# A change to a kernel

A Trainium2 kernel in Tile for eight cores. Each change is traced through the code before it is run; then its result is given, and at the end why.

## The inputs

From the reference program:

~~~python
kernel_name = 'mk_adj_resnorm_d2_adj_r2_957858'
~~~

The reference program's inputs, by name, type and shape, before any split over the cores:

~~~text
x: bfloat16 [16, 512, 512]
adj: bfloat16 [16, 512, 512]
L0_gnn_router_w: bfloat16 [512, 4]
L0_gnn_router_b: bfloat16 [4]
L0_gnn_expert_w: bfloat16 [4, 512, 512]
L0_gnn_bn_gamma: bfloat16 [4, 512]
L0_gnn_bn_beta: bfloat16 [4, 512]
L1_gnn_Wq: bfloat16 [512, 512]
L1_gnn_Wk: bfloat16 [512, 512]
L1_gnn_Wv: bfloat16 [512, 512]
L1_gnn_Wo: bfloat16 [512, 512]
~~~

## The kernel

This version passes the check below.

~~~python
import contextlib
from collections import deque
import numpy as np
import concourse.bass as bass
from concourse import mybir
from concourse.kernels.custom_comms.operand import get_peer_info
from concourse.libnrt import ArmIdentity
F32 = mybir.dt.float32
BF16 = mybir.dt.bfloat16
I32 = mybir.dt.int32
AF = mybir.ActivationFunctionType
ALU = mybir.AluOpType
AX = mybir.AxisListType
PE = mybir.EngineType.PE
POOL = mybir.EngineType.Pool
ACT = mybir.EngineType.Activation
DVE = mybir.EngineType.DVE
SP = mybir.EngineType.SP
NB = 2
N = 512
D = 512
T = 4
NE = 4
NH = 16
HD = 32
BN_EPS = 1e-5
LN_EPS = 1e-5
GROUPS = [list(range(8))]
def input_shard_spec():
    return {
        "x": (("core_a", "core_b", "hbm"), None, None),
        "adj": (("core_a", "core_b", "hbm"), None, None),
    }
def kernel(tc, ins, outs):
    nc = tc.nc
    x, adj, out = ins["x"], ins["adj"], outs[0]
    pid = nc.sync.partition_id()
    ident_np = np.eye(128, dtype=np.float32)
    sel_np = np.zeros((128, 16), np.float32)
    for p in range(128):
        sel_np[p, p % 8] = 1.0
    sel_np[0:8, 8] = 1.0
    sel_np[8:16, 9] = 1.0
    sel_np[:, 10:14] = np.arange(4)[None, :]
    ident_d = nc.inline_tensor(ident_np, "ident_f32")
    sel_d = nc.inline_tensor(sel_np, "sel_f32")
    pa_of = {}
    for k in range(128):
        a = ArmIdentity(k, n=128)
        pa_of[a.logical] = a.pa
    with contextlib.ExitStack() as st:
        cp = st.enter_context(tc.sbuf_pool(name="const", bufs=1))
        wp = st.enter_context(tc.sbuf_pool(name="work", bufs=1))
        pp = st.enter_context(tc.sbuf_pool(name="probs", bufs=2))
        sp = st.enter_context(tc.sbuf_pool(name="small", bufs=2))
        ps = st.enter_context(tc.psum_pool(name="ps", bufs=5))
        po = st.enter_context(tc.psum_pool(name="po", bufs=2))
        pf = st.enter_context(tc.psum_pool(name="pf", bufs=1))
        def bank(dt=F32):
            return ps.tile([128, 512 if dt == F32 else 1024], dt, name="s", tag="s")
        def olbank(dt=F32):
            return po.tile([128, 512 if dt == F32 else 1024], dt, name="ol", tag="ol")
        def fbank():
            return pf.tile([128, 512], F32, name="f", tag="f")
        st.enter_context(tc.manual_schedule(engines={PE, ACT, DVE, SP}))
        nc.scalar.preload_act_table_set("natural_log_exp_and_others")
        xn = [wp.tile([128, T, D], BF16, name=f"xn{b}", tag=f"A{b}") for b in range(NB)]
        an = [wp.tile([128, T, N], BF16, name=f"an{b}", tag=f"B{b}") for b in range(NB)]
        identf = cp.tile([128, 128], F32, name="identf")
        self32 = cp.tile([128, 16], F32, name="self32")
        rwb = cp.tile([128, T, NE], BF16, name="rwb")
        rbb = cp.tile([128, NE], BF16, name="rbb")
        gb = cp.tile([32, 128], BF16, name="gb")
        wraw = {}
        def load_w(w):
            wraw[w] = wp.tile([128, T, D], BF16, name=f"raw{w}", tag=f"R{w}")
            nc.sync.dma_start(out=wraw[w][:], in_=ins[f"L1_gnn_{w}"][:, :].rearrange("(t p) h -> p t h", p=128))
        nc.scalar.dma_start(out=identf[:], in_=ident_d[:, :])
        for b in range(NB):
            xv = x[b].rearrange("(t p) d -> p t d", p=128)
            av_ = adj[b].rearrange("(t p) m -> p t m", p=128)
            if b == 0:
                for i in range(2):
                    nc.sync.dma_start(out=xn[b][:, 2 * i : 2 * i + 2, :], in_=xv[:, 2 * i : 2 * i + 2, :])
                for i in range(2):
                    nc.sync.dma_start(out=an[b][:, 2 * i : 2 * i + 2, :], in_=av_[:, 2 * i : 2 * i + 2, :])
            else:
                nc.sync.dma_start(out=xn[b][:], in_=xv)
                nc.sync.dma_start(out=an[b][:], in_=av_)
        for w in ("Wq", "Wk"):
            load_w(w)
        nc.scalar.dma_start(out=rwb[:], in_=ins["L0_gnn_router_w"][:, :].rearrange("(t p) e -> p t e", p=128))
        nc.scalar.dma_start(out=rbb[:], in_=ins["L0_gnn_router_b"][:].partition_broadcast(128))
        nc.gpsimd.dma_start(out=self32[:], in_=sel_d[:, :])
        nc.gpsimd.dma_start(out=gb[0:16, :], in_=ins["L0_gnn_bn_gamma"][:, :].rearrange("e (t k) -> (e t) k", k=128))
        nc.gpsimd.dma_start(out=gb[16:32, :], in_=ins["L0_gnn_bn_beta"][:, :].rearrange("e (t k) -> (e t) k", k=128))
        warm = cp.tile([128, 512], BF16, name="warm")
        nc.vector.memset(warm[:], 0.0)
        def warm_pe(n):
            w = olbank()
            for _ in range(n):
                nc.tensor.matmul(w[:], lhsT=warm[:, 0:128], rhs=warm[:], start=True, stop=True)
        warm_pe(9)
        ones_f = cp.tile([128, 128], F32, name="ones_f")
        nc.vector.memset(ones_f[:], 1.0)
        ones32 = cp.tile([128, 32], BF16, name="ones32")
        nc.vector.memset(ones32[:], 1.0)
        eps = cp.tile([128, 1], F32, name="eps")
        nc.vector.memset(eps[:], LN_EPS)
        identb = cp.tile([128, 128], BF16, name="identb")
        nc.vector.tensor_copy(identb[:], identf[:])
        rwf = cp.tile([128, T, NE], F32, name="rwf")
        nc.vector.tensor_copy(rwf[:], rwb[:])
        def rsqrt_eps(dst, src):
            nc.scalar.activation(dst, src, AF.Ln, bias=eps[:])
            nc.scalar.activation(dst, dst, AF.Exp, scale=-0.5)
        xT = [wp.tile([128, T, N], BF16, name=f"xT{b}", tag=f"X{b}") for b in range(NB)]
        aT = [wp.tile([128, T, N], BF16, name=f"aT{b}", tag=f"D{b}") for b in range(NB)]
        eT = [wp.tile([128, T, N], BF16, name=f"eT{b}") for b in range(NB)]
        oT = [wp.tile([128, T, N], F32, name=f"oT{b}", tag=f"Z{b}") for b in range(NB)]
        tT = [wp.tile([128, T, N], BF16, name=f"tT{b}", tag=f"F{b}") for b in range(NB)]
        wsel = [wp.tile([128, T, D], BF16, name=f"wsel{b}", tag=f"C{b}") for b in range(NB)]
        ST = cp.tile([128, NB, T, 2], F32, name="ST")
        xs = cp.tile([128, NB, T], F32, name="xs")
        sc = cp.tile([1, NB, NE], F32, name="sc")
        oh1 = cp.tile([1, NB, NE], F32, name="oh1")
        oh = cp.tile([128, NB, NE], F32, name="oh")
        idx = cp.tile([1, NB], I32, name="idx")
        iota = self32[:, 10:14]
        def transpose4(src, outs_, t_outer):
            order = [(t, h) for t in range(T) for h in range(T)] if t_outer else [(t, h) for h in range(T) for t in range(T)]
            for t, h in order:
                nc.tensor.transpose(
                    outs_[h][:, t * 128 : (t + 1) * 128], src[:, t, h * 128 : (h + 1) * 128], identb[:]
                )
        def x_transpose(b):
            tps = [bank(BF16) for _ in range(T)]
            transpose4(xn[b], tps, b == 0)
            for h in range(T):
                nc.scalar.activation(xT[b][:, h, :], tps[h][:, 0:512], AF.Copy, accum_out=xs[:, b, h : h + 1])
        def adj_transpose(b):
            tps = [bank(BF16), olbank(BF16), olbank(BF16), bank(BF16)]
            transpose4(an[b], tps, b == 0)
            for m in range(T):
                nc.vector.tensor_copy(aT[b][:, m, :], tps[m][:, 0:512])
        def route(b):
            spm = fbank()
            for h in range(T):
                nc.tensor.matmul(
                    spm[0:1, 0:NE], lhsT=xs[:, b, h : h + 1], rhs=rwf[:, h, :], start=h == 0, stop=h == T - 1,
                )
            nc.vector.scalar_tensor_tensor(
                sc[:, b, :], spm[0:1, 0:NE], 1.0 / N, rbb[0:1, :], op0=ALU.mult, op1=ALU.add
            )
            mx = sp.tile([1, 1], F32, name="mx")
            nc.vector.tensor_reduce(mx[:], sc[:, b, :], axis=AX.X, op=ALU.max)
            pen = sp.tile([1, NE], F32, name="pen")
            nc.vector.tensor_scalar(pen[:], sc[:, b, :], mx[:], 4.0, op0=ALU.is_lt, op1=ALU.mult)
            nc.vector.tensor_tensor(pen[:], pen[:], iota[0:1, :], op=ALU.add)
            mi = sp.tile([1, 1], F32, name="mi")
            nc.vector.tensor_reduce(mi[:], pen[:], axis=AX.X, op=ALU.min)
            nc.vector.tensor_scalar_min(mi[:], mi[:], 3.0)
            nc.vector.tensor_copy(idx[:, b : b + 1], mi[:])
            nc.vector.tensor_scalar(oh1[:, b, :], iota[0:1, :], mi[:], None, op0=ALU.is_equal)
            ev = nc.sync.value_load(idx[0:1, b : b + 1], min_val=0, max_val=NE - 1)
            nc.sync.dma_start(
                out=wsel[b][:],
                in_=ins["L0_gnn_expert_w"][bass.ds(ev, 1), :, :].rearrange("e (t p) k -> p (e t) k", p=128),
            )
        def agg(b, extra_dve=None):
            for h in range(T):
                tps = bank()
                for m in range(T):
                    nc.tensor.matmul(
                        tps[:], lhsT=xn[b][:, m, h * 128 : (h + 1) * 128], rhs=aT[b][:, m, :],
                        start=m == 0, stop=m == T - 1,
                    )
                nc.vector.tensor_copy(tT[b][:, h, :], tps[:])
                if extra_dve:
                    extra_dve(h)
        def expert(b, extra_act=None, extra_dve=None):
            for k in range(T):
                ops = bank()
                for h in range(T):
                    nc.tensor.matmul(
                        ops[:], lhsT=wsel[b][:, h, k * 128 : (k + 1) * 128], rhs=tT[b][:, h, :],
                        start=h == 0, stop=h == T - 1,
                    )
                nc.scalar.activation(oT[b][:, k, :], ops[:], AF.Copy)
                bs = sp.tile([128, 6], F32, name="bs")
                nc.vector.bn_stats(bs[:], ops[:])
                nc.vector.bn_aggr(ST[:, b, k, :], bs[:])
                if extra_act:
                    extra_act(k)
                if extra_dve:
                    extra_dve(k)
        rsw = {w: cp.tile([128, T], F32, name=f"rs{w}") for w in ("Wq", "Wk", "Wv")}
        def row_mean(w, t):
            junk = sp.tile([128, D], BF16, name="junk")
            nc.scalar.activation(junk[:], wraw[w][:, t, :], AF.Copy, scale=1.0 / D, accum_out=rsw[w][:, t : t + 1])
        def center(w, t):
            nc.vector.tensor_scalar(wraw[w][:, t, :], wraw[w][:, t, :], rsw[w][:, t : t + 1], None, op0=ALU.subtract)
        x_transpose(0)
        adj_transpose(0)
        route(0)
        for t in range(T):
            row_mean("Wq", t)
        agg(0)
        x_transpose(1)
        adj_transpose(1)
        route(1)
        for w in ("Wv", "Wo"):
            load_w(w)
        ohp = fbank()
        nc.tensor.matmul(
            ohp[:, 0 : NB * NE], lhsT=ones_f[0:1, :], rhs=oh1[:].rearrange("p b e -> p (b e)"), start=True, stop=True
        )
        nc.vector.tensor_copy(oh[:].rearrange("p b e -> p (b e)"), ohp[:, 0 : NB * NE])
        ohs = cp.tile([16, NE], F32, name="ohs")
        nc.vector.tensor_scalar(ohs[:], oh[0:16, 0, :], self32[0:16, 8:9], None, op0=ALU.mult)
        nc.vector.scalar_tensor_tensor(ohs[:], oh[0:16, 1, :], self32[0:16, 9:10], ohs[:], op0=ALU.mult, op1=ALU.add)
        oha = cp.tile([128, NE], F32, name="oha")
        with tc.collective(replica_groups=GROUPS, shared_outs=[oha[:]], sems=1) as cc:
            (recv,) = cc.sems
            inc = cc.remote_dma_broadcast_einops(oha[:], ohs[:], remote_sem=recv, repeat="R p f -> S (R p) f")
            cc.wait_inc(recv, inc, acquire=[oha[:]])
        expert(0, extra_act=lambda k: row_mean("Wk", k))
        for t in range(T):
            row_mean("Wv", t)
        nc.scalar.activation(eT[0][:, 0:2], aT[0][:, 0:2], AF.Exp, scale=2.0)
        agg(1, extra_dve=lambda h: center("Wq", h))
        match = cp.tile([128, NB], F32, name="match")
        mtmp = cp.tile([128, NB, NE], F32, name="mtmp")
        nc.vector.tensor_tensor(
            mtmp[:], oh[:], oha[:].unsqueeze(1).to_broadcast([128, NB, NE]), op=ALU.mult
        )
        nc.vector.tensor_reduce(match[:], mtmp[:], axis=AX.X, op=ALU.add)
        expert(1, extra_dve=lambda k: center("Wk", k) if k < 3 else None)
        wT = {w: wp.tile([128, T, D], BF16, name=f"wT{w}") for w in ("Wq", "Wk", "Wv", "Wo")}
        def transpose_w(w, act=(1, 3), tiles=range(T)):
            for h in tiles:
                tp = bank(BF16)
                for t in range(T):
                    nc.tensor.transpose(tp[:, t * 128 : (t + 1) * 128], wraw[w][:, t, h * 128 : (h + 1) * 128], identb[:])
                if h in act:
                    nc.scalar.activation(wT[w][:, h, :], tp[:, 0:512], AF.Copy)
                else:
                    nc.vector.tensor_copy(wT[w][:, h, :], tp[:, 0:512])
        transpose_w("Wo", act=range(T))
        cps = olbank()
        nc.tensor.matmul(cps[:, 0:NB], lhsT=ones_f[:], rhs=match[:], start=True, stop=True)
        gps = olbank(BF16)
        nc.tensor.transpose(gps[:, 0:32], gb[:], identb[0:32, 0:32])
        transpose_w("Wq", act=(0, 1), tiles=range(2))
        nc.scalar.activation(eT[0][:, 2:4], aT[0][:, 2:4], AF.Exp, scale=2.0)
        nc.scalar.activation(eT[1][:, 2:4], aT[1][:, 2:4], AF.Exp, scale=2.0)
        sq = cp.tile([128, NB, T], F32, name="sq")
        nc.vector.tensor_tensor(sq[:], ST[:, :, :, 0], ST[:, :, :, 0], op=ALU.mult)
        nc.vector.tensor_tensor(ST[:, :, :, 1], ST[:, :, :, 1], sq[:], op=ALU.add)
        sps = fbank()
        nc.tensor.transpose(sps[0:16, 0:128], ST[:].rearrange("p b t s -> p (b t s)"), identf[:])
        stm = cp.tile([16, 128], F32, name="stm")
        nc.vector.tensor_copy(stm[:], sps[0:16, 0:128])
        sta = cp.tile([128, 128], F32, name="sta")
        with tc.collective(replica_groups=GROUPS, shared_outs=[sta[:]], sems=1) as cc:
            (recv,) = cc.sems
            inc = cc.remote_dma_broadcast_einops(sta[:], stm[:], remote_sem=recv, repeat="R p f -> S (R p) f")
            cc.wait_inc(recv, inc, acquire=[sta[:]])
        cnt = cp.tile([128, NB], F32, name="cnt")
        rcnt = cp.tile([128, NB], F32, name="rcnt")
        nc.vector.tensor_scalar(cnt[:], cps[:, 0:NB], 0.125, 1.0 / N, op0=ALU.mult, op1=ALU.max)
        nc.vector.reciprocal(rcnt[:], cnt[:])
        nc.vector.tensor_tensor(match[:], match[:], rcnt[:], op=ALU.mult)
        selm = cp.tile([128, NB, 8], F32, name="selm")
        nc.vector.tensor_tensor(
            selm[:], match[:].unsqueeze(2).to_broadcast([128, NB, 8]),
            self32[:, 0:8].unsqueeze(1).to_broadcast([128, NB, 8]), op=ALU.mult,
        )
        gbT = cp.tile([128, 2, NE, T], F32, name="gbT")
        nc.vector.tensor_copy(gbT[:], gps[:, 0:32].rearrange("p (a e t) -> p a e t", a=2, e=NE))
        gsel = cp.tile([128, 2, NB, T], F32, name="gsel")
        for b in range(NB):
            gtmp = sp.tile([128, 2, T, NE], F32, name="gtmp")
            nc.vector.tensor_tensor(
                gtmp[:],
                gbT[:].rearrange("p a e t -> p a t e"),
                oh[:, b, :].unsqueeze(1).unsqueeze(1).to_broadcast([128, 2, T, NE]),
                op=ALU.mult,
            )
            nc.vector.tensor_reduce(gsel[:, :, b, :], gtmp[:], axis=AX.X, op=ALU.add)
        center("Wk", 3)
        for t in range(T):
            center("Wv", t)
        transpose_w("Wq", tiles=(2, 3))
        transpose_w("Wk")
        transpose_w("Wv")
        warm_pe(2)
        pst = fbank()
        nc.tensor.matmul(pst[:, 0:16], lhsT=sta[:], rhs=selm[:].rearrange("p b c -> p (b c)"), start=True, stop=True)
        mv = pst[:, 0:16].rearrange("p (b t s) -> p b t s", b=NB, s=2)
        m2 = cp.tile([128, NB, T], F32, name="m2")
        mean = cp.tile([128, NB, T], F32, name="mean")
        nc.vector.tensor_copy(mean[:], mv[:, :, :, 0])
        nc.vector.tensor_tensor(m2[:], mean[:], mean[:], op=ALU.mult)
        nc.vector.tensor_tensor(m2[:], mv[:, :, :, 1], m2[:], op=ALU.subtract)
        av = cp.tile([128, NB, T], F32, name="av")
        bv = cp.tile([128, NB, T], F32, name="bv")
        rsqrt_eps(av[:], m2[:])
        nc.vector.tensor_tensor(av[:], av[:], gsel[:, 0], op=ALU.mult)
        nc.vector.tensor_tensor(bv[:], mean[:], av[:], op=ALU.mult)
        nc.vector.tensor_tensor(bv[:], gsel[:, 1], bv[:], op=ALU.subtract)
        warm_pe(7)
        chunks = [(0, 0, 2), (0, 2, 2), (1, 0, 2), (1, 2, 1), (1, 3, 1)]
        G = [wp.tile([128, 7, nt, D], BF16, name=f"G{i}") for i, (_, _, nt) in enumerate(chunks)]
        ob = [wp.tile([128, T, D], BF16, name=f"ob{b}", tag=["RWv", "RWo"][b]) for b in range(NB)]
        oTn = [wp.tile([128, T, N], BF16, name=f"oTn{b}", tag=["RWq", "RWk"][b]) for b in range(NB)]
        zT = [wp.tile([128, T, N], BF16, name=f"zT{b}", tag=f"F{b}") for b in range(NB)]
        zs = [wp.tile([128, T, N], BF16, name=f"zs{b}", tag=f"C{b}") for b in range(NB)]
        qT = [wp.tile([128, T, N], BF16, name=f"qT{b}", tag=f"A{b}") for b in range(NB)]
        kT = [wp.tile([128, T, N], BF16, name=f"kT{b}", tag=f"B{b}") for b in range(NB)]
        V = [wp.tile([128, T, D], BF16, name=f"V{b}", tag=f"D{b}") for b in range(NB)]
        rstd = [cp.tile([128, T], F32, name=f"rstd{b}") for b in range(NB)]
        rbc = [wp.tile([128, N], F32, name=f"rbc{b}") for b in range(NB)]
        zq = {}
        ys = {}
        def y_tile(b, k):
            y = ys[b, k] = sp.tile([128, N], BF16, name="y", bufs=4)
            nc.scalar.activation(y[:], oT[b][:, k, :], AF.Relu, scale=av[:, b, k : k + 1], bias=bv[:, b, k : k + 1])
        def z_tile(b, k, eng):
            if k == 0:
                zq[b] = wp.tile([128, T, N], BF16, name=f"zq{b}", tag="zq")
            nc.vector.tensor_tensor(zT[b][:, k, :], ys.pop((b, k))[:], xT[b][:, k, :], op=ALU.add)
            eng.tensor_tensor(zq[b][:, k, :], zT[b][:, k, :], zT[b][:, k, :], op=ALU.mult)
        def stats_mm(b, f, ks=range(T)):
            for k in ks:
                for t in range(T):
                    for i, src in enumerate((zT[b], zq[b])):
                        nc.tensor.matmul(
                            f[:, 2 * t + i : 2 * t + i + 1], lhsT=src[:, k, t * 128 : (t + 1) * 128],
                            rhs=ones32[:, 0:1], start=k == 0 and t == 0 and i == 0,
                            stop=k == T - 1 and t == T - 1 and i == 1,
                        )
        mzs, vzs = {}, {}
        def stats_dve(b, f):
            mz = mzs[b] = cp.tile([128, T, 2], F32, name=f"mz{b}")
            nc.vector.tensor_scalar(mz[:].rearrange("p t i -> p (t i)"), f[:, 0 : 2 * T], 1.0 / D, None, op0=ALU.mult)
            vz = vzs[b] = cp.tile([128, T], F32, name=f"vz{b}")
            nc.vector.tensor_tensor(vz[:], mz[:, :, 0], mz[:, :, 0], op=ALU.mult)
            nc.vector.tensor_tensor(vz[:], mz[:, :, 1], vz[:], op=ALU.subtract)
        def stats_act(b):
            rsqrt_eps(rstd[b][:], vzs[b][:])
        def bcast_mm(b, f):
            for t in range(T):
                nc.tensor.transpose(
                    f[:, t * 128 : (t + 1) * 128], rstd[b][:, t : t + 1].to_broadcast([128, 128]), identf[:]
                )
        def bcast_post(b, f):
            nc.vector.tensor_copy(rbc[b][:], f[:])
        def zscale(b):
            for k in range(T):
                nc.gpsimd.tensor_tensor(zs[b][:, k, :], zT[b][:, k, :], rbc[b][:], op=ALU.mult)
        def qk_mm(b, d, w, f):
            for h in range(T):
                nc.tensor.matmul(
                    f[:], lhsT=wT[w][:, h, d * 128 : (d + 1) * 128], rhs=zT[b][:, h, :], start=h == 0, stop=h == T - 1
                )
        def qk_post(b, d, w, f):
            dst = qT if w == "Wq" else kT
            nc.vector.tensor_tensor(dst[b][:, d, :], f[:], rbc[b][:], op=ALU.mult)
        def v_mm(b, t, f):
            for h in range(T):
                nc.tensor.matmul(
                    f[:], lhsT=zT[b][:, h, t * 128 : (t + 1) * 128], rhs=wT["Wv"][:, h, :], start=h == 0, stop=h == T - 1
                )
        def v_post(b, t, f):
            nc.vector.tensor_scalar(V[b][:, t, :], f[:], rstd[b][:, t : t + 1], None, op0=ALU.mult)
        def wo_mm(b, t, f, ds=range(T), first=True, last=True):
            for d in ds:
                nc.tensor.matmul(
                    f[:], lhsT=oTn[b][:, d, t * 128 : (t + 1) * 128], rhs=wT["Wo"][:, d, :],
                    start=first and d == ds[0], stop=False if not last else d == ds[-1],
                )
        def res_mm(b, t, f):
            for k in range(T):
                nc.tensor.matmul(
                    f[:, k * 128 : (k + 1) * 128], lhsT=zs[b][:, k, t * 128 : (t + 1) * 128], rhs=identb[:],
                    start=k == 0, stop=False,
                )
        lnv = {}
        def ln_copy(b, t, f):
            z2 = lnv[b, t] = sp.tile([128, D], F32, name="z2"), sp.tile([128, 3], F32, name="mvt")
            nc.vector.tensor_copy(z2[0][:], f[:])
        def ln_stats(b, t, src=None):
            z2, mvt = lnv[b, t]
            bs = sp.tile([128, 6], F32, name="lbs")
            nc.vector.bn_stats(bs[:], z2[:])
            nc.vector.bn_aggr(mvt[:, 0:2], bs[:])
        def ln_act(b, t):
            mvt = lnv[b, t][1]
            rsqrt_eps(mvt[:, 2:3], mvt[:, 1:2])
        def ln_out(b, t):
            z2, mvt = lnv.pop((b, t))
            nc.vector.tensor_scalar(
                ob[b][:, t, :], z2[:], mvt[:, 0:1], mvt[:, 2:3], op0=ALU.subtract, op1=ALU.mult
            )
        outv = out[:, :, :].rearrange("(r b) (t p) c -> b p r t c", b=NB, p=128)
        def send(i, cc):
            recv = cc.sems[i]
            g = G[i]
            b, t0, nt = chunks[i]
            for arm in tc.SwitchCoreId([POOL], n=128):
                r = arm.logical % 8
                base = arm.logical - r
                root = pa_of[base]
                if r == 0:
                    total = 0
                    for s in range(1, 8):
                        total += get_peer_info(pa_of[base + s], root).peer_dma_mask.bit_count()
                    cc.wait_entry_barrier(synchronizes=[g[:]])
                    cc.wait_inc(recv, total, acquire=[g[:]])
                else:
                    info = get_peer_info(arm.pa, root)
                    cc.remote_dma(
                        g[:, r - 1].rearrange("p t c -> p (t c)"),
                        ob[b][:, t0 : t0 + nt, :].rearrange("p t c -> p (t c)"),
                        remote_sem=recv, pid=info.peer_pid, routing_id=info.peer_routing_id,
                        dma_engine_mask=info.peer_dma_mask,
                    )
            nc.sync.dma_start(out=outv[b, :, 0, t0 : t0 + nt], in_=ob[b][:, t0 : t0 + nt, :], cond=pid == 0)
            for r in range(1, 8):
                nc.sync.dma_start(out=outv[b, :, r, t0 : t0 + nt], in_=g[:, r - 1], cond=pid == 0)
        units = deque()
        early, dve_jobs, act_jobs = {}, {}, {}
        def unit(mm, dve):
            units.append((mm, dve))
        def run_pe(g):
            if units:
                mm, dve = units.popleft()
                f = fbank()
                mm(f)
                early.setdefault(g, []).append(lambda: dve(f, g))
        def run(jobs, g):
            for fn in jobs.pop(g, []):
                fn()
        def qk_unit(b, d, w):
            unit(lambda f: qk_mm(b, d, w, f), lambda f, g: qk_post(b, d, w, f))
        def v_unit(b, t):
            unit(lambda f: v_mm(b, t, f), lambda f, g: v_post(b, t, f))
        def wo_unit(b, t, cc):
            def mm(f):
                res_mm(b, t, f)
                wo_mm(b, t, f, first=False)
            def post(f, g):
                ln_copy(b, t, f)
                dve_jobs.setdefault(g, []).append(lambda: ln_stats(b, t))
                act_jobs.setdefault(g + 1, []).append(lambda: ln_act(b, t))
                def finish():
                    ln_out(b, t)
                    for i, (cb, t0, nt) in enumerate(chunks):
                        if (cb, t0 + nt - 1) == (b, t):
                            send(i, cc)
                dve_jobs.setdefault(g + 1, []).append(finish)
            unit(mm, post)
        groups = []
        for b, n0, nw in ((0, 0, 256), (0, 256, 256), (1, 0, 256), (1, 256, 128), (1, 384, 128)):
            for q in range(T):
                for m0 in range(0, T, 512 // nw):
                    groups.append((b, n0, nw, q, range(m0, m0 + 512 // nw)))
        p2s, ols = {}, {}
        def scores(g):
            b, n0, nw, q, ms = groups[g]
            tiles = [bank() for _ in range(4)]
            for i, m in enumerate(ms):
                for j in range(4):
                    nc.tensor.matmul(
                        tiles[j][:, i * nw : (i + 1) * nw],
                        lhsT=kT[b][32 * j : 32 * j + 32, q, m * 128 : (m + 1) * 128],
                        rhs=qT[b][32 * j : 32 * j + 32, q, n0 : n0 + nw],
                        start=True, stop=True,
                    )
            return tiles
        def probs(g, tiles):
            b, n0, nw, q, ms = groups[g]
            nm = len(ms)
            p = pp.tile([128, 4, nm, nw], BF16, name="p", bufs=2)
            p2 = pp.tile([128, 4, nm, nw], BF16, name="p2", bufs=3)
            for j in range(4):
                nc.scalar.activation(
                    p[:, j], tiles[j][:].rearrange("p (a n) -> p a n", a=nm), AF.Exp, scale=float(D) ** -0.5
                )
                if j % 2:
                    for i in range(0, nm, 2):
                        nc.vector.tensor_tensor(
                            p2[:, j - 1 : j + 1, i : i + 2], p[:, j - 1 : j + 1, i : i + 2],
                            eT[b][:, ms[0] + i : ms[0] + i + 2, n0 : n0 + nw].unsqueeze(1).to_broadcast([128, 2, 2, nw]),
                            op=ALU.mult,
                        )
                if j == 1:
                    run(early, g)
            p2s[g] = p2
        def pv(g):
            b, n0, nw, q, ms = groups[g]
            if ms[0] == 0:
                ols[b, n0, q] = olbank()
            ol = ols[b, n0, q]
            p2 = p2s.pop(g)
            for i, m in enumerate(ms):
                for j in range(4):
                    h = 4 * q + j
                    nc.tensor.matmul(
                        ol[32 * j : 32 * j + 32, 0:nw], lhsT=V[b][:, m, h * 32 : h * 32 + 32], rhs=p2[:, j, i, :],
                        start=m == 0, stop=False,
                    )
                for j in range(4):
                    nc.tensor.matmul(
                        ol[32 * j : 32 * j + 32, nw : 2 * nw], lhsT=ones32[:], rhs=p2[:, j, i, :],
                        start=False, stop=m == T - 1,
                    )
        def normalize(g):
            b, n0, nw, q, ms = groups[g]
            if ms[-1] == T - 1:
                ol = ols.pop((b, n0, q))
                lr = sp.tile([128, nw], F32, name="lr")
                nc.scalar.activation(lr[:], ol[:, nw : 2 * nw], AF.Ln)
                nc.scalar.activation(lr[:], lr[:], AF.Exp, scale=-1.0)
                nc.vector.tensor_tensor(oTn[b][:, q, n0 : n0 + nw], ol[:, 0:nw], lr[:], op=ALU.mult)
        with tc.collective(
            replica_groups=GROUPS, shared_outs=[g[:] for g in G], sems=len(G),
            alternate_barrier_sems=True,
        ) as cc:
            for k in range(T):
                y_tile(0, k)
            y_tile(1, 0)
            fk, fq, f = olbank(), olbank(), fbank()
            for k in range(T):
                z_tile(0, k, nc.vector)
                for w, dst in (("Wk", fk), ("Wq", fq)):
                    nc.tensor.matmul(dst[:], lhsT=wT[w][:, k, 0:128], rhs=zT[0][:, k, :], start=k == 0, stop=k == T - 1)
                stats_mm(0, f, [k])
            nc.scalar.activation(eT[1][:, 0:2], aT[1][:, 0:2], AF.Exp, scale=2.0)
            stats_dve(0, f)
            stats_act(0)
            fk1 = bank()
            qk_mm(0, 1, "Wk", fk1)
            fb = bank()
            bcast_mm(0, fb)
            nc.scalar.activation(rbc[0][:], fb[:], AF.Copy)
            fv0, fv1 = bank(), fbank()
            v_mm(0, 0, fv0)
            qk_post(0, 0, "Wk", fk)
            qk_post(0, 0, "Wq", fq)
            qk_post(0, 1, "Wk", fk1)
            y_tile(1, 1)
            nc.scalar.activation(V[0][:, 0, :], fv0[:], AF.Copy, scale=rstd[0][:, 0:1])
            s0 = scores(0)
            v_mm(0, 1, fv1)
            early.setdefault(0, []).append(lambda: v_post(0, 1, fv1))
            late_v = {}
            for t in (2, 3):
                late_v[t] = olbank()
                v_mm(0, t, late_v[t])
                early.setdefault(t - 2, []).append(lambda t=t: v_post(0, t, late_v[t]))
            qk_unit(0, 1, "Wq")
            for d in (2, 3):
                qk_unit(0, d, "Wk")
                qk_unit(0, d, "Wq")
            def stats_post(f, g):
                stats_dve(1, f)
                act_jobs.setdefault(g, []).append(lambda: stats_act(1))
            unit(lambda f: stats_mm(1, f), stats_post)
            unit(lambda f: bcast_mm(1, f), lambda f, g: bcast_post(1, f))
            for t in range(T - 1):
                v_unit(1, t)
            wo_unit(0, 0, cc)
            wo_unit(0, 1, cc)
            for d in (0, 1):
                qk_unit(1, d, "Wk")
                qk_unit(1, d, "Wq")
            v_unit(1, 3)
            for d in (2, 3):
                qk_unit(1, d, "Wk")
                qk_unit(1, d, "Wq")
            wo_unit(0, 2, cc)
            wo_unit(0, 3, cc)
            last = len(groups) - 1
            dve_jobs[0] = [lambda: z_tile(1, 0, nc.gpsimd), lambda: y_tile(1, 2)]
            dve_jobs[1] = [lambda: z_tile(1, 1, nc.gpsimd), lambda: y_tile(1, 3)]
            dve_jobs[2] = [lambda: z_tile(1, 2, nc.gpsimd)]
            dve_jobs[3] = [lambda: z_tile(1, 3, nc.gpsimd)]
            dve_jobs.setdefault(4, []).append(lambda: zscale(0))
            dve_jobs.setdefault(15, []).append(lambda: zscale(1))
            for g in range(last + 1):
                if g == 26:
                    wo_unit(1, 0, cc)
                    wo_unit(1, 1, cc)
                if g == 30:
                    wo_unit(1, 2, cc)
                tiles = scores(g) if g else s0
                if g >= 2:
                    pv(g - 2)
                run_pe(g)
                probs(g, tiles)
                run(act_jobs, g)
                run(dve_jobs, g)
                if g >= 2:
                    normalize(g - 2)
            pv(last - 1)
            normalize(last - 1)
            run(act_jobs, last + 1)
            run(dve_jobs, last + 1)
            assert not units and not early and not act_jobs and not dve_jobs
            tail = bank()
            res_mm(1, 3, tail)
            wo_mm(1, 3, tail, ds=range(0, 3), first=False, last=False)
            pv(last)
            normalize(last)
            wo_mm(1, 3, tail, ds=range(3, 4), first=False)
            lnv[1, 3] = tail, sp.tile([128, 3], F32, name="mvt")
            ln_stats(1, 3)
            ln_act(1, 3)
            ln_out(1, 3)
            send(4, cc)
~~~

## The check

Each version is built for the chip and then run in the instruction-level simulator with its race detector on. The run must end, and the outputs must be finite and agree with the reference within bounds. A version can fail by a data race, a semaphore race, a deadlock, NaN or inf, wrong values, a read of memory that it has not written, or a refusal by the build. The simulator fills memory that was never written with NaN and refuses most reads of bytes that still belong to an earlier tile. Tile gives a tile its slot at its first write; tiles of one tag take their slots in the order in which the code first writes them, while other ready work may be reordered; a deadlock over slots is found when the kernel is built.

## Change 1, to the kernel above

~~~diff
--- before.py
+++ after.py
@@ -97,7 +97,7 @@
         warm = cp.tile([128, 512], BF16, name="warm")
         nc.vector.memset(warm[:], 0.0)
         def warm_pe(n):
-            w = olbank()
+            w = fbank()
             for _ in range(n):
                 nc.tensor.matmul(w[:], lhsT=warm[:, 0:128], rhs=warm[:], start=True, stop=True)
         warm_pe(9)
@@ -105,6 +105,8 @@
         nc.vector.memset(ones_f[:], 1.0)
         ones32 = cp.tile([128, 32], BF16, name="ones32")
         nc.vector.memset(ones32[:], 1.0)
+        inv_d = cp.tile([128, 1], BF16, name="inv_d")
+        nc.vector.memset(inv_d[:], 1.0 / D)
         eps = cp.tile([128, 1], F32, name="eps")
         nc.vector.memset(eps[:], LN_EPS)
         identb = cp.tile([128, 128], BF16, name="identb")
@@ -211,6 +213,25 @@
         route(1)
         for w in ("Wv", "Wo"):
             load_w(w)
+        def gsel_compute():
+            gps = olbank(BF16)
+            nc.tensor.transpose(gps[:, 0:32], gb[:], identb[0:32, 0:32])
+            nc.vector.tensor_copy(gbT[:], gps[:, 0:32].rearrange("p (a e t) -> p a e t", a=2, e=NE))
+            for b in range(NB):
+                gtmp = sp.tile([128, 2, T, NE], F32, name="gtmp")
+                nc.vector.tensor_tensor(
+                    gtmp[:],
+                    gbT[:].rearrange("p a e t -> p a t e"),
+                    oh[:, b, :].unsqueeze(1).unsqueeze(1).to_broadcast([128, 2, T, NE]),
+                    op=ALU.mult,
+                )
+                nc.vector.tensor_reduce(gsel[:, :, b, :], gtmp[:], axis=AX.X, op=ALU.add)
+        gbT = cp.tile([128, 2, NE, T], F32, name="gbT")
+        gsel = cp.tile([128, 2, NB, T], F32, name="gsel")
+        expert(0, extra_act=lambda k: row_mean("Wk", k), extra_dve=lambda k: center("Wq", k))
+        for t in range(T):
+            row_mean("Wv", t)
+        nc.scalar.activation(eT[0][:, 0:2], aT[0][:, 0:2], AF.Exp, scale=2.0)
         ohp = fbank()
         nc.tensor.matmul(
             ohp[:, 0 : NB * NE], lhsT=ones_f[0:1, :], rhs=oh1[:].rearrange("p b e -> p (b e)"), start=True, stop=True
@@ -224,18 +245,15 @@
             (recv,) = cc.sems
             inc = cc.remote_dma_broadcast_einops(oha[:], ohs[:], remote_sem=recv, repeat="R p f -> S (R p) f")
             cc.wait_inc(recv, inc, acquire=[oha[:]])
-        expert(0, extra_act=lambda k: row_mean("Wk", k))
-        for t in range(T):
-            row_mean("Wv", t)
-        nc.scalar.activation(eT[0][:, 0:2], aT[0][:, 0:2], AF.Exp, scale=2.0)
-        agg(1, extra_dve=lambda h: center("Wq", h))
+        agg(1, extra_dve=lambda h: center("Wk", h))
+        gsel_compute()
         match = cp.tile([128, NB], F32, name="match")
         mtmp = cp.tile([128, NB, NE], F32, name="mtmp")
         nc.vector.tensor_tensor(
             mtmp[:], oh[:], oha[:].unsqueeze(1).to_broadcast([128, NB, NE]), op=ALU.mult
         )
         nc.vector.tensor_reduce(match[:], mtmp[:], axis=AX.X, op=ALU.add)
-        expert(1, extra_dve=lambda k: center("Wk", k) if k < 3 else None)
+        expert(1, extra_dve=lambda k: center("Wv", k))
         wT = {w: wp.tile([128, T, D], BF16, name=f"wT{w}") for w in ("Wq", "Wk", "Wv", "Wo")}
         def transpose_w(w, act=(1, 3), tiles=range(T)):
             for h in tiles:
@@ -249,11 +267,7 @@
         transpose_w("Wo", act=range(T))
         cps = olbank()
         nc.tensor.matmul(cps[:, 0:NB], lhsT=ones_f[:], rhs=match[:], start=True, stop=True)
-        gps = olbank(BF16)
-        nc.tensor.transpose(gps[:, 0:32], gb[:], identb[0:32, 0:32])
-        transpose_w("Wq", act=(0, 1), tiles=range(2))
-        nc.scalar.activation(eT[0][:, 2:4], aT[0][:, 2:4], AF.Exp, scale=2.0)
-        nc.scalar.activation(eT[1][:, 2:4], aT[1][:, 2:4], AF.Exp, scale=2.0)
+        transpose_w("Wq", act=range(T))
         sq = cp.tile([128, NB, T], F32, name="sq")
         nc.vector.tensor_tensor(sq[:], ST[:, :, :, 0], ST[:, :, :, 0], op=ALU.mult)
         nc.vector.tensor_tensor(ST[:, :, :, 1], ST[:, :, :, 1], sq[:], op=ALU.add)
@@ -276,32 +290,22 @@
             selm[:], match[:].unsqueeze(2).to_broadcast([128, NB, 8]),
             self32[:, 0:8].unsqueeze(1).to_broadcast([128, NB, 8]), op=ALU.mult,
         )
-        gbT = cp.tile([128, 2, NE, T], F32, name="gbT")
-        nc.vector.tensor_copy(gbT[:], gps[:, 0:32].rearrange("p (a e t) -> p a e t", a=2, e=NE))
-        gsel = cp.tile([128, 2, NB, T], F32, name="gsel")
-        for b in range(NB):
-            gtmp = sp.tile([128, 2, T, NE], F32, name="gtmp")
-            nc.vector.tensor_tensor(
-                gtmp[:],
-                gbT[:].rearrange("p a e t -> p a t e"),
-                oh[:, b, :].unsqueeze(1).unsqueeze(1).to_broadcast([128, 2, T, NE]),
-                op=ALU.mult,
-            )
-            nc.vector.tensor_reduce(gsel[:, :, b, :], gtmp[:], axis=AX.X, op=ALU.add)
-        center("Wk", 3)
-        for t in range(T):
-            center("Wv", t)
-        transpose_w("Wq", tiles=(2, 3))
         transpose_w("Wk")
         transpose_w("Wv")
-        warm_pe(2)
+        for b in range(NB):
+            for h in range(2):
+                if b or h:
+                    nc.scalar.activation(
+                        eT[b][:, 2 * h : 2 * h + 2], aT[b][:, 2 * h : 2 * h + 2], AF.Exp, scale=2.0
+                    )
+        warm_pe(3)
         pst = fbank()
         nc.tensor.matmul(pst[:, 0:16], lhsT=sta[:], rhs=selm[:].rearrange("p b c -> p (b c)"), start=True, stop=True)
         mv = pst[:, 0:16].rearrange("p (b t s) -> p b t s", b=NB, s=2)
         m2 = cp.tile([128, NB, T], F32, name="m2")
         mean = cp.tile([128, NB, T], F32, name="mean")
         nc.vector.tensor_copy(mean[:], mv[:, :, :, 0])
-        nc.vector.tensor_tensor(m2[:], mean[:], mean[:], op=ALU.mult)
+        nc.vector.tensor_tensor(m2[:], mv[:, :, :, 0], mean[:], op=ALU.mult)
         nc.vector.tensor_tensor(m2[:], mv[:, :, :, 1], m2[:], op=ALU.subtract)
         av = cp.tile([128, NB, T], F32, name="av")
         bv = cp.tile([128, NB, T], F32, name="bv")
@@ -337,15 +341,16 @@
                     for i, src in enumerate((zT[b], zq[b])):
                         nc.tensor.matmul(
                             f[:, 2 * t + i : 2 * t + i + 1], lhsT=src[:, k, t * 128 : (t + 1) * 128],
-                            rhs=ones32[:, 0:1], start=k == 0 and t == 0 and i == 0,
+                            rhs=inv_d[:], start=k == 0 and t == 0 and i == 0,
                             stop=k == T - 1 and t == T - 1 and i == 1,
                         )
         mzs, vzs = {}, {}
         def stats_dve(b, f):
-            mz = mzs[b] = cp.tile([128, T, 2], F32, name=f"mz{b}")
-            nc.vector.tensor_scalar(mz[:].rearrange("p t i -> p (t i)"), f[:, 0 : 2 * T], 1.0 / D, None, op0=ALU.mult)
+            mz = f[:, 0 : 2 * T].rearrange("p (t i) -> p t i", i=2)
+            mc = mzs[b] = cp.tile([128, T], F32, name=f"mz{b}")
+            nc.vector.tensor_copy(mc[:], mz[:, :, 0])
             vz = vzs[b] = cp.tile([128, T], F32, name=f"vz{b}")
-            nc.vector.tensor_tensor(vz[:], mz[:, :, 0], mz[:, :, 0], op=ALU.mult)
+            nc.vector.tensor_tensor(vz[:], mz[:, :, 0], mc[:], op=ALU.mult)
             nc.vector.tensor_tensor(vz[:], mz[:, :, 1], vz[:], op=ALU.subtract)
         def stats_act(b):
             rsqrt_eps(rstd[b][:], vzs[b][:])
@@ -364,9 +369,9 @@
                 nc.tensor.matmul(
                     f[:], lhsT=wT[w][:, h, d * 128 : (d + 1) * 128], rhs=zT[b][:, h, :], start=h == 0, stop=h == T - 1
                 )
-        def qk_post(b, d, w, f):
+        def qk_post(b, d, w, f, rb=None, n=slice(0, N)):
             dst = qT if w == "Wq" else kT
-            nc.vector.tensor_tensor(dst[b][:, d, :], f[:], rbc[b][:], op=ALU.mult)
+            nc.vector.tensor_tensor(dst[b][:, d, n], f[:, n], (rbc[b] if rb is None else rb)[:, n], op=ALU.mult)
         def v_mm(b, t, f):
             for h in range(T):
                 nc.tensor.matmul(
@@ -427,14 +432,16 @@
                         dma_engine_mask=info.peer_dma_mask,
                     )
             nc.sync.dma_start(out=outv[b, :, 0, t0 : t0 + nt], in_=ob[b][:, t0 : t0 + nt, :], cond=pid == 0)
-            for r in range(1, 8):
-                nc.sync.dma_start(out=outv[b, :, r, t0 : t0 + nt], in_=g[:, r - 1], cond=pid == 0)
+            for t in range(nt):
+                nc.sync.dma_start(out=outv[b, :, 1:8, t0 + t], in_=g[:, :, t], cond=pid == 0)
         units = deque()
         early, dve_jobs, act_jobs = {}, {}, {}
         def unit(mm, dve):
             units.append((mm, dve))
         def run_pe(g):
-            if units:
+            if not units:
+                warm_pe(2)
+            else:
                 mm, dve = units.popleft()
                 f = fbank()
                 mm(f)
@@ -531,35 +538,36 @@
             for k in range(T):
                 y_tile(0, k)
             y_tile(1, 0)
+            y_tile(1, 1)
             fk, fq, f = olbank(), olbank(), fbank()
             for k in range(T):
                 z_tile(0, k, nc.vector)
                 for w, dst in (("Wk", fk), ("Wq", fq)):
                     nc.tensor.matmul(dst[:], lhsT=wT[w][:, k, 0:128], rhs=zT[0][:, k, :], start=k == 0, stop=k == T - 1)
                 stats_mm(0, f, [k])
-            nc.scalar.activation(eT[1][:, 0:2], aT[1][:, 0:2], AF.Exp, scale=2.0)
             stats_dve(0, f)
             stats_act(0)
-            fk1 = bank()
-            qk_mm(0, 1, "Wk", fk1)
+            fv0 = bank()
+            v_mm(0, 0, fv0)
             fb = bank()
             bcast_mm(0, fb)
             nc.scalar.activation(rbc[0][:], fb[:], AF.Copy)
-            fv0, fv1 = bank(), fbank()
-            v_mm(0, 0, fv0)
+            fk1 = bank()
+            qk_mm(0, 1, "Wk", fk1)
             qk_post(0, 0, "Wk", fk)
-            qk_post(0, 0, "Wq", fq)
-            qk_post(0, 1, "Wk", fk1)
-            y_tile(1, 1)
+            qk_post(0, 0, "Wq", fq, n=slice(0, 256))
             nc.scalar.activation(V[0][:, 0, :], fv0[:], AF.Copy, scale=rstd[0][:, 0:1])
             s0 = scores(0)
-            v_mm(0, 1, fv1)
-            early.setdefault(0, []).append(lambda: v_post(0, 1, fv1))
+            qk_post(0, 0, "Wq", fq, n=slice(256, 512))
+            qk_post(0, 1, "Wk", fk1)
             late_v = {}
-            for t in (2, 3):
-                late_v[t] = olbank()
+            for t, mk in ((1, fbank), (2, olbank), (3, olbank)):
+                late_v[t] = mk()
                 v_mm(0, t, late_v[t])
-                early.setdefault(t - 2, []).append(lambda t=t: v_post(0, t, late_v[t]))
+                if t == 1:
+                    v_post(0, t, late_v[t])
+                else:
+                    early.setdefault(t - 2, []).append(lambda t=t: v_post(0, t, late_v[t]))
             qk_unit(0, 1, "Wq")
             for d in (2, 3):
                 qk_unit(0, d, "Wk")
@@ -611,8 +619,9 @@
             assert not units and not early and not act_jobs and not dve_jobs
             tail = bank()
             res_mm(1, 3, tail)
-            wo_mm(1, 3, tail, ds=range(0, 3), first=False, last=False)
+            wo_mm(1, 3, tail, ds=range(0, 2), first=False, last=False)
             pv(last)
+            wo_mm(1, 3, tail, ds=range(2, 3), first=False, last=False)
             normalize(last)
             wo_mm(1, 3, tail, ds=range(3, 4), first=False)
             lnv[1, 3] = tail, sp.tile([128, 3], F32, name="mvt")
~~~

### Trace

1. Hunks in order.
   - `warm_pe` moves from tag `ol` (2 banks) to tag `f` (1 bank).
   - New const tile `inv_d` [128,1] BF16.
   - `gsel_compute` takes `gps`, `gbT`, `gtmp`, `gsel` earlier.
   - `expert(0)`, `row_mean("Wv")` and one `eT[0]` exp move ahead of `ohp` and the first collective.
   - The `center` calls shift: Wq into `expert(0)`, Wk into `agg(1)`, Wv into `expert(1)`.
   - `transpose_w("Wq")` becomes whole; the other `eT` exps go after the Wv transposes.
   - `m2`, `stats_mm` and `stats_dve` change operands.
   - `qk_post` gains column slices.
   - Output DMAs run per `t` instead of per rank.
   - `run_pe` warms when idle.
   - The prologue is reordered; the tail splits `wo_mm`.

2. Does the single `f` bank create a cycle? Before the attention phase its users on PE are `warm_pe(9)`, `spm` of routes 0 and 1, `ohp`, `sps`, `warm_pe(3)`, `pst`, `warm_pe(7)`, then the statistics `f`. The DVE reader of `spm` is the `sc` instruction, that of `ohp` is the `oh` copy, that of `sps` is the `stm` copy, and `pst` ends with the `m2` subtract. Each reader is issued on DVE without needing a later PE instruction. `warm_pe(7)` now waits for `m2`, which costs time only. A warm tile has only matmul accessors, so it frees at their end.

3. Moved centring: is each row mean ready? `row_mean("Wq", t)` precedes `agg(0)`. `row_mean("Wk", k)` is in `expert(0)`, ahead of `agg(1)`. `row_mean("Wv", t)` follows `expert(0)`, ahead of `expert(1)`. All three `center` loops cover 0..3, so the removed `center("Wk", 3)` is replaced, and every transpose of Wq, Wk and Wv comes after its centring. Wo was never centred.

4. First collective: `ohs` is made from `oh`, which comes from `ohp`, now traced after `expert(0)`. `expert(0)` needs `wsel[0]`, whose DMA sits on SP in `route(0)`, before the `route(1)` load. Nothing in `expert(0)` needs `oha`. The DVE instruction that waits for the collective is still the `mtmp` product, after `agg(1)`. No cycle.

5. `gsel_compute()` reads `oh`, `gb` and `identb`. `oh` is copied just before the collective; `gb` comes from the opening DMAs. `gbT` and `gsel` are created before the call. The BF16 transpose writes 32 adjacent elements, an even unit-step run, which lands properly. The later `gsel[:, 0]` and `gsel[:, 1]` read complete data.

6. `eT` coverage: the early call writes `eT[0][:,0:2]`. The loop skips b=0,h=0 and writes the other three halves. `V[0]` and `V[1]` reuse tags D0 and D1 of `aT`; all readers of `aT` are now traced before those writes. `eT` is first read in `probs(0)`, later still.

7. Statistics: `inv_d` holds 1/512, exact in BF16, so `f` columns 2t and 2t+1 hold mean and mean square. `mz` is a view of PSUM. Is there an instruction with two PSUM inputs? `tensor_tensor(vz, mz[:,:,0], mc)` pairs PSUM with SBUF; the next pairs `mz[:,:,1]` with `vz`. The changed `m2` pairs `mv` with `mean` in SBUF. The Trainium skill limits VectorE to one PSUM tensor input; all three respect that. Only the first statistics matmul has `start`, and its bank is apart from `fk` and `fq`.

8. Tag `y`, four slots: y(0,0..3) fill them. y(1,0) waits for `z_tile(0,0)`, and y(1,1) now waits for `z_tile(0,1)`. Those DVE additions need `zT[0]` and `xT[0]`, and `zq[0]` is written on DVE as well. No ACT instruction behind y(1,1) feeds them, so ACT proceeds to `stats_act(0)`.

9. Tag `s`, five slots: fv0, fb, fk1, then score tiles 0 and 1 fill them. Tiles 2 and 3 need fv0 and fb. Their readers are the ACT copies to `V[0][:,0]` and `rbc[0]`, both traced before `scores(0)` and dependent only on earlier PE work and `rstd[0]`. fk1 is freed by a DVE product traced after `scores(0)`; do the scores need it? Four tiles fit in five minus one, so no. Even if the late DVE products had to await the scores, nothing would close.

10. `scores(0)` has n0=0, nw=256, q=0, m=0,1: it reads `qT[0][:,0,0:256]` and `kT[0][:,0,0:256]`, both written. Columns 256:512 of `qT` are first read at g=8, after `qk_post(..., n=slice(256, 512))`. The slice shapes are [128,256] on all three operands.

11. `ol` and `f` in the prologue: fk and fq hold both `ol` banks; `late_v[2]` and `late_v[3]` wait for `qk_post` of fk and of both fq halves, all earlier on DVE. `late_v[1]` takes `f` after `stats_dve(0)`. `v_post(0,1)` runs at once, after `scores(0)` on PE. `pv(0)` at g=2 reads V tiles 0 and 1; `pv(1)` at g=3 reads 2 and 3, posted in `early[0]` and `early[1]`.

12. Idle warming: 23 units fill g=0..22, so g=23..25 warm; two more units go at 26 and 27; 28 and 29 warm; 30 has a unit; 31 warms. Each prior `f` is read in the previous group's `early` jobs, for instance `ln_copy` at g=22. PE waits for that DVE copy, which needs no later PE instruction. The final assertion holds.

13. Output DMA: `outv[b, :, 1:8, t0 + t]` is [128,7,512] and `g[:, :, t]` is [128,7,512]. Rank r maps to index r-1, as before. For nt=2 both t are written. At 7 runs of 1 KiB per partition the descriptor count stays tiny. The waits on `g` lie in the unchanged `send` arms.

14. Tail: heads block 2 uses `oTn[1][:,2]`, written by `normalize(last - 1)` (group 30, q=2), before. Blocks 0,1 then 2 then 3 accumulate without `start`; only the third stops. `pv(last)` writes an `ol` bank, not `tail`.

15. Space: work tiles 172032 bytes (G alone 57344), probs 20480, small about 12928, const about 5024 with `inv_d` padded to 32. Total about 210464 against about 208 KiB. Tight, yet growth is 32 bytes. Any builder scratch for collectives is not printed.

16. Forecast: no fault found. The riskiest new access is the split `qk_post` of fq around `scores(0)`, closed by the disjoint halves 0:256 and 256:512 and by the five-slot count. The version should pass.

Verdict before the run: it passes the check (chance of passing: 87 in 100).

### Result

The version passed the check.

## Why change 1 passed

A near version deadlocked:

~~~text
concourse.bass_interp.DeadlockException: Deadlock detected!
Tile f_822 (needed by I-823, InstMatmult from kernel.py::369) is waiting for a slot of tag 'f' (without tag= or offset=, a tile's tag is its name) of pool 'pf' (bufs=1); all of that tag's slots are held by f_817.
If the tiles on a line above must be live at the same time, raise bufs= for their tag or give some of them another tag.
Core 0, ins I-824, InstMatmult from kernel.py::369 deadlocked waiting for instruction I-823, InstMatmult from kernel.py::369 to start in instruction I-824
[cut]
~~~

From that version to this one:

~~~diff
--- before.py
+++ after.py
@@ -562,8 +562,11 @@
             qk_post(0, 1, "Wk", fk1)
             late_v = {}
-            for t, mk in ((1, olbank), (2, olbank), (3, fbank)):
+            for t, mk in ((1, fbank), (2, olbank), (3, olbank)):
                 late_v[t] = mk()
                 v_mm(0, t, late_v[t])
-                early.setdefault(0 if t == 1 else 1, []).append(lambda t=t: v_post(0, t, late_v[t]))
+                if t == 1:
+                    v_post(0, t, late_v[t])
+                else:
+                    early.setdefault(t - 2, []).append(lambda t=t: v_post(0, t, late_v[t]))
             qk_unit(0, 1, "Wq")
             for d in (2, 3):
~~~

The tight place is the single `f` bank at group 0. Under `tc.manual_schedule(engines={PE, ACT, DVE, SP})` PE and DVE follow code order, and `pf` has `bufs=1`. `run_pe(0)` takes `fbank()` for the first unit, `qk_unit(0, 1, "Wq")`, so the preceding `f` tile must have had its last read placed on DVE ahead of that unit's own post.

Here that tile is `late_v[1]`. `if t == 1: v_post(0, t, late_v[t])` issues its read at once, so DVE frees the bank before group 0.

The near version put `late_v[3]` in `fbank` and its `v_post` in `early[1]`. `run_pe(0)` then asked for the bank, and its post went into `early[0]`. DVE reached that post first; it needs the unit's matmuls, which need the bank, which only the later `v_post(0, 3)` frees. The message fits: `f_822`, needed by I-823, waits for the slot held by `f_817`, and I-824 waits for I-823 to start. The message does not name `f_817`, but line 369 is the matmul of `qk_mm` by the hunk header of the change, and the numbers from `f_817` to `f_822` leave room for just the four matmuls of `v_mm(0, 3)`, so `f_817` is `late_v[3]`.

The kernel before the change also gave `fv1` an `fbank` tile, but queued its `v_post` in `early[0]` before `run_pe(0)` appended its post. The deciding rule comes from the code and the message: one slot, freed only by its tile's last access (here a DVE read), with engines in code order.

On a chip. No chip run of this version is shown, and a pass in the simulator leaves that open.

The trace in hindsight. Step 11 decided it with "`v_post(0,1)` runs at once", but it never followed `f` on to `run_pe(0)`. Step 12 is false in "Each prior `f` is read in the previous group's `early` jobs": at g=0 the prior tile is `late_v[1]`, read by the direct `v_post`; at g=24, 25, 26, 29 and 30 it is a warm tile with no reader. Step 16 put the main risk in the split `qk_post`, while the near run shows it in the `f` hand-off. The unit count (23, then 2, then 1) and the byte total (210464) recount correctly. The pass settles step 15's doubt about unprinted builder scratch: the build found space.

To carry over. When a change reassigns tiles to a one-slot PSUM tag in a manually ordered schedule, check that the old tile's last reader precedes, on its own engine, every instruction that depends on the next tile of that tag, including the first trip of the loop that follows.
